# A change to a kernel

A Trainium2 kernel in raw Bass. Each change is traced through the code before it is run; then its result is given, and at the end why.

## The inputs

From the reference program:

~~~python
kernel_name = 'mk_adaln_d2_jaxref_r8_8c3f34'
~~~

The reference program's inputs, by name, type and shape:

~~~text
L0_attn_x: float32 [1, 2048, 128]
L0_attn_Wq: float32 [128, 128]
L0_attn_bq: float32 [128]
L0_attn_Wk: float32 [128, 128]
L0_attn_bk: float32 [128]
L0_attn_Wv: float32 [128, 128]
L0_attn_bv: float32 [128]
L0_ffn_cn_w1: float32 [128, 128]
L0_ffn_cn_b1: float32 [128]
L0_ffn_cn_w2: float32 [128, 64]
L0_ffn_cn_b2: float32 [64]
L0_ffn_cn_w3: float32 [64, 32]
L0_ffn_cn_b3: float32 [32]
L0_ffn_cn_w4: float32 [32, 1]
L0_ffn_cn_b4: float32 [1]
L0_ffn_gc_w1: float32 [128, 64]
L0_ffn_gc_b1: float32 [64]
L0_ffn_gc_w2: float32 [64, 32]
L0_ffn_gc_b2: float32 [32]
L0_ffn_gc_w3: float32 [32, 1]
L0_ffn_gc_b3: float32 [1]
L0_ffn_adaptive_range: float32 [1]
L0_c: float32 [1, 128]
L0_wmod: float32 [128, 768]
L1_attn_W_qkv: float32 [128, 384]
L1_attn_b_qkv: float32 [384]
L1_attn_W_proj: float32 [128, 128]
L1_attn_b_proj: float32 [128]
L1_ffn_w_router: float32 [8, 128]
L1_ffn_w_fc: float32 [8, 64, 128]
L1_ffn_w_proj: float32 [8, 128, 64]
L1_c: float32 [1, 128]
L1_wmod: float32 [128, 768]
~~~

## The kernel

This version passes the check below. Parts that the changes do not touch are left out, as marked.

~~~python
from contextlib import ExitStack
import concourse.bass as bass
from concourse import mybir
P = 128
C = 512
TPC = C // P
ALU = mybir.AluOpType
ACT = mybir.ActivationFunctionType
AX = mybir.AxisListType
F32 = mybir.dt.float32
BF16 = mybir.dt.bfloat16
LN_EPS = 1e-5
GATE_FLOOR = 0.25
MASKED = -1e30
CYCLES = 3
HEAD_DIM_L1 = 8
EXPERTS = 8
# ... lines 18 to 21 left out
def build(nc, x, Wq, bq, Wk, bk, Wv, bv, cn_w1, cn_b1, cn_w2, cn_b2, cn_w3, cn_b3, cn_w4, cn_b4,
          gc_w1, gc_b1, gc_w2, gc_b2, gc_w3, gc_b3, adaptive_range, c0, wmod0,
          W_qkv, b_qkv, W_proj, b_proj, w_router, w_fc, w_proj, c1, wmod1, out):
    _, S, D = x.shape
    T = S // P
    G = S // C
    H2, H3 = cn_w2.shape[1], cn_w3.shape[1]
# ... lines 29 to 31 left out
    with ExitStack() as ctx:
# ... lines 33 to 40 left out
        hT = ybuf[:, 1, :]
        kT = ybuf[:, 2, :]
        qT = sb("qT", [P, S])
        v = sb("v", [P, T, D])
        ident = sb("ident", [P, P])
# ... lines 46 to 79 left out
        g1s = sb("g1s", [P, H2])
        g2s = sb("g2s", [H2, H3])
        g3s = sb("g3s", [H3, 1])
        g3b = sb("g3b", [H3, P])
# ... lines 84 to 88 left out
        gb1s = sb("gb1s", [H2, 1])
        gb2s = sb("gb2s", [H3, 1])
        gb3s = sb("gb3s", [P, 1])
        gb3h = sb("gb3h", [P, 1])
# ... lines 93 to 95 left out
        ctx_mean = sb("ctx_mean", [P, 1])
        g_a1 = sb("g_a1", [H2, 1])
        g_a2 = sb("g_a2", [H3, 1])
        g_th = sb("g_th", [P, 1])
# ... lines 100 to 104 left out
        bqkv1 = sb("bqkv1", [P, 3])
        bv1_b = sb("bv1_b", [P, P])
        wproj1 = sb("wproj1", [P, P])
        bproj_row = sb("bproj_row", [P, P])
        wvT1 = sb("wvT1", [P, P])
        wvp1 = sb("wvp1", [P, P])
# ... lines 111 to 114 left out
        wrT = sb("wrT", [P, EXPERTS])
# ... lines 116 to 120 left out
        mv = sb("mv", [P, 4 * T, 2])
        veps = sb("veps", [P, 4 * T])
        rstd = sb("rstd", [P, 4 * T])
        nrm = sb("nrm", [P, G, TPC, P])
        probs = sb("probs", [P, 2, S])
        pT = sb("pT", [P, 4, TPC, P])
# ... lines 127 to 131 left out
        scores = sb("scores", [P, 2, S])
# ... lines 133 to 135 left out
        mult = sb("mult", [P, S], BF16)
        edge_bias = sb("edge_bias", [P, 2])
        qbuf = sb("qbuf", [P, 2, P])
# ... lines 139 to 142 left out
        attended = sb("attended", [P, TPC, D])
        vT = qT
        q1T = qT
# ... lines 146 to 151 left out
        a3 = sb("a3", [2 * H3, 2, C])
        warm = sb("warm", [P, 1])
        lg = sb("lg", [P, T, EXPERTS])
        lgmax = sb("lgmax", [P, T])
        ranked = sb("ranked", [P, T, EXPERTS])
# ... lines 157 to 173 stand in the diff
        ld_bias0 = sem("ld_bias0")
        ld_c = sem("ld_c")
# ... lines 176 to 191 left out
        wv1T_ready = sem("wv1T_ready")
        wmoe_ready = sem("wmoe_ready")
        wvp_psum = sem("wvp_psum")
        wvp_ready = sem("wvp_ready")
        dve_chain = sem("dve_chain")
# ... lines 197 to 204 left out
        lnT_psum = sem("lnT_psum")
        lnT_ready = sem("lnT_ready")
        kv_psum = sem("kv_psum")
        kv_ready = sem("kv_ready")
# ... lines 209 to 215 left out
        attn_added = sem("attn_added")
# ... lines 217 to 223 left out
        th_ready = [sem(f"th_ready{r}") for r in range(2)]
        y_ready = [sem(f"y_ready{r}") for r in range(2)]
        tw_psum = sem("tw_psum")
        tw_ready = sem("tw_ready")
        ctx_ready = sem("ctx_ready")
        gc_psum = sem("gc_psum")
        gc_ready = sem("gc_ready")
        gain_ready = sem("gain_ready")
        ffnT_psum = sem("ffnT_psum")
        q1_ready = sem("q1_ready")
        bn_done = sem("bn_done")
        s1_psum = sem("s1_psum")
        s1_ready = sem("s1_ready")
        signs_ready = sem("signs_ready")
        bands_done = sem("bands_done")
        exp1_done = sem("exp1_done")
        p1T_psum = sem("p1T_psum")
        p1T_ready = sem("p1T_ready")
        attn1_psum = sem("attn1_psum")
        attn1_added = sem("attn1_added")
# ... lines 244 to 247 left out
        fc_psum = sem("fc_psum")
        mask_psum = sem("mask_psum")
        relu_ready = sem("relu_ready")
# ... lines 251 to 258 left out
            return sum(nchunks(j) for j in range(i))
        def width(i, c):
# ... lines 261 to 272 stand in the diff
        OUT_BANK = (4, 7)
        PICK_BANK = (5, 0)
# ... lines 275 to 279 left out
        QKV_JOBS = 4 * G
# ... lines 281 to 334 left out
        def _(pool):
# ... lines 336 to 351 left out
            def ln_rstd(ph, g):
# ... lines 353 to 355 left out
                pool.tensor_scalar(veps[:, s], mv[:, s, 1], LN_EPS, None, ALU.add).then_inc(pool_chain, 1)
                pool.wait_ge(pool_chain, n + (3 if ph == 0 else 4))
                pool.tensor_tensor(rstd[:, s], veps[:, s], neghalf[:, :], ALU.pow).then_inc(rstd_ready, 1)
# ... lines 359 to 375 left out
            for g in range(G):
                pool.wait_ge(norm_ready, g + 1)
                pool.tensor_tensor(xres[:, g * TPC:(g + 1) * TPC, :], xres[:, g * TPC:(g + 1) * TPC, :],
                                   add0_row[:, :].unsqueeze(1).to_broadcast([P, TPC, P]),
                                   ALU.add).then_inc(res_biased, 1)
            for g in range(G):
                ln_rstd(1, g)
            for g in range(G):
                ln_rstd(2, g)
# ... lines 385 to 391 stand in the diff
                pool.wait_ge(stats_ready, g + (3 * G + 1))
                pool.tensor_tensor(veps[:, s], mv[:, s, 1], epsilon[:, :], ALU.add).then_inc(pool_chain, 1)
                pool.wait_ge(pool_chain, g + (3 * G + 4))
                pool.tensor_tensor(rstd[:, s], veps[:, s], neghalf[:, :], ALU.pow).then_inc(rstd_ready, 1)
                pool.tensor_copy(xres[:, bass.ds(g * TPC, TPC), :], attended[:, :, :]).then_inc(res_biased, 1)
            pool.wait_ge(kv_ready, 3)
# ... lines 398 to 400 left out
            for g in range(G):
                pool.wait_ge(norm_ready, 2 * G + g + 1)
                pool.tensor_tensor(xres[:, g * TPC:(g + 1) * TPC, :], xres[:, g * TPC:(g + 1) * TPC, :],
                                   add1_row[:, :].unsqueeze(1).to_broadcast([P, TPC, P]),
# ... lines 405 to 411 stand in the diff
                    next_query(g * TPC + (t + 5), (t + 1) % 2)
# ... lines 413 to 418 left out
        def _(act):
# ... lines 420 to 427 left out
            nc.scalar.activation(tanh_c[:, :], c_col[:, :], ACT.Tanh, scale=0.5).then_inc(tanh_c_ready, 1)
            act.wait_ge(w0T_psum, 1)
            nc.scalar.activation(wqkvT0[:, 0:2, :], bank[0].rearrange("p (n e) -> p n e", n=4)[:, 0:2, :],
                                 ACT.Copy).then_inc(w0T_ready, 1)
            def affine(dst, g, src, layer, shift, scale):
                return nc.scalar.activation(dst[:, g * C:(g + 1) * C], src, ACT.Identity,
                                            bias=modc[:, layer, shift:shift + 1],
                                            scale=modp[:, layer, scale:scale + 1])
            def fetch_side(j):
                act.wait_ge(side_psum, j + 1)
                g, what, src = j // 4, j % 4, side_bank(j)
                if j >= QKV_JOBS:
                    ins = affine(yT, j - QKV_JOBS, src, 0, 3, 4)
                elif what == 0:
                    ins = affine(hT, g, src, 0, 0, 1)
                elif what == 3:
                    ins = nc.scalar.activation(v[:, g * TPC:(g + 1) * TPC, :],
                                               src.rearrange("p (t e) -> p t e", t=TPC), ACT.Copy)
                elif what == 1:
                    ins = nc.scalar.activation(qT[:, g * C:(g + 1) * C], src, ACT.Identity,
                                               bias=bq0_scaled[:, :], scale=SCALE0)
                else:
                    ins = nc.scalar.activation(kT[:, g * C:(g + 1) * C], src, ACT.Identity, bias=bqk0[:, 1:2])
# ... lines 451 to 454 left out
            def exp_tile(i):
# ... lines 456 to 458 left out
                for c in range(nchunks(i)):
                    w = width(i, c)
                    nc.scalar.activation(probs0[i % 3][:, c * C:c * C + w],
                                         bank[(first_chunk(i) + c) % SRING][:, 0:w], ACT.Exp,
                                         bias=negmax[:, i:i + 1],
# ... lines 464 to 477 left out
            def fetch_twisted(k):
                act.wait_ge(tw_psum, k + 1)
                nc.scalar.activation(vT[:, k * C:(k + 1) * C], bank[TWIST_BANK[k]], ACT.Copy).then_inc(tw_ready, 1)
# ... lines 481 to 484 left out
            def gelu2(r, cyc):
                act.wait_ge(h2_psum[r], cyc + 1)
                nc.scalar.activation(a2[:, r, :], bank[4 + r], ACT.Gelu, bias=cb2[:, :]).then_inc(h2_ready[r], 1)
            def gelu3(r, cyc):
                act.wait_ge(h3_psum[r], cyc + 1)
                nc.scalar.activation(a3[:, r, :], bank[4 + r][0:2 * H3, :], ACT.Gelu, bias=cb3[:, :])\
                  .then_inc(h3_ready[r], 1)
            def tanh_z(r, cyc):
                for u in range(2):
# ... lines 494 to 515 stand in the diff
                tanh_z(1, cyc)
                gelu3(0, cyc)
                tanh_z(0, cyc)
            with act.Fori(0, CYCLES - 1) as cyc:
# ... lines 520 to 522 left out
                gelu2(1, cyc + 1)
# ... lines 524 to 576 stand in the diff
                act.wait_ge(bands_done, j + 1)
                nc.scalar.activation(probs[:, u, :], probs[:, u, :], ACT.Exp, bias=negmax1[:, u:u + 1],
# ... lines 579 to 599 stand in the diff
                    attend_act(pair * 2 + u, u, True)
# ... lines 601 to 627 stand in the diff
            square(G * TPC - 1)
        @block.vector
        def _(dve):
            links = [0]
            def link(ins):
                links[0] += 1
                ins.then_inc(dve_chain, 1)
                dve.wait_ge(dve_chain, links[0])
            def nrm_free(n):
# ... lines 637 to 640 left out
                else:
                    dve.wait_ge(lnT_psum, n - 2 * G + 1)
# ... lines 643 to 746 left out
            for i in range(T):
# ... lines 748 to 761 left out
                if i == T - 2:
# ... lines 763 to 770 stand in the diff
                if n > 1:
                    link(nc.vector.reduce_sum(rsum[:, i:i + 1], rs[:, i, 0:n], AX.X))
                link(nc.vector.reciprocal(rinv[:, i:i + 1], rsum[:, i:i + 1] if n > 1 else rs[:, i, 0:1]))
                dve.wait_ge(attn_psum, i + 1)
                dve.wait_ge(res_biased, i // TPC + 1)
                nc.vector.scalar_tensor_tensor(out=xres[:, i, :], in0=bank[7][:, 0:P], scalar=rinv[:, i:i + 1],
                                               in1=xres[:, i, :], op0=ALU.mult, op1=ALU.add).then_inc(attn_added, 1)
                if i % TPC == TPC - 1:
                    dve.wait_ge(attn_added, i + 1)
# ... lines 780 to 786 left out
            nc.vector.tensor_scalar(ctx_mean[:, :], ctx_sum[:, :], 1.0 / S, None, ALU.mult).then_inc(ctx_ready, 1)
            dve.wait_ge(wvp_psum, 1)
# ... lines 789 to 792 left out
            dve.wait_ge(gc_ready, 3)
# ... lines 794 to 797 left out
            dve.wait_ge(tw_ready, G)
            def coupling(r, u, cyc):
                dve.wait_ge(th_ready[r], cyc * 2 + (u + 1))
                nc.vector.tensor_scalar(cpl[:, r, u, :], th[:, r, u, :], cpl_b[:, :], cpl_a[:, :],
                                        ALU.mult, ALU.add).then_inc(dve_chain, 1)
# ... lines 803 to 831 left out
            def last_gain(g):
# ... lines 833 to 835 left out
                dve.wait_ge(dve_chain, links[0])
                ins = nc.vector.tensor_tensor(gain[:, r, u, :], cpl[:, r, u, :], vT[:, g * C:(g + 1) * C], ALU.mult)
                if g < 2:
                    link(ins)
                    ys = yT_last[:, g * C:(g + 1) * C]
                    ins = nc.vector.tensor_tensor(ys, ys, gain[:, r, u, :], ALU.add)
                ins.then_inc(gain_ready, 1)
# ... lines 843 to 858 left out
            def lower_bands(u, a, b):
                for k in range(2):
                    last = nc.vector.tensor_scalar(band[:, k, a:b], scores[:, u, a:b], BAND_EDGES[k] / SCALE1,
                                                   BAND_STEPS[k], ALU.is_ge, ALU.mult)
                return last
# ... lines 864 to 875 stand in the diff
                  .then_inc(dve_chain, 1)
                if i is not None:
                    add_attention(i, u, t)
                    dve.wait_ge(attn1_added, i + 1)
                dve.wait_ge(dve_chain, at + 1)
                nc.vector.tensor_tensor(band_sum[:, 0, :], band[:, 0, :], band[:, 1, :], ALU.add)
                if i is not None:
                    nc.vector.bn_stats(st[:, 3 * T + t, :], attended[:, t, :]).then_inc(bn_done, 1)
                dve.wait_ge(dve_chain, at + 2)
                nc.vector.tensor_scalar(band_sum[:, 1, :], band[:, 2, :], BAND_STEPS[2], BAND_BASE,
                                        ALU.mult, ALU.add).then_inc(dve_chain, 1)
                if i is not None:
                    dve.wait_ge(bn_done, i + 1)
                dve.wait_ge(dve_chain, at + 3)
                nc.vector.tensor_tensor(mult[:, :], band_sum[:, 0, :], band_sum[:, 1, :], ALU.add)\
                  .then_inc(dve_chain, 1)
# ... lines 892 to 895 left out
                dve.wait_ge(dve_chain, at + 4)
# ... lines 897 to 899 left out
                nc.vector.tensor_tensor_reduce(out=probs[:, u, :], in0=mult[:, :], in1=s, scale=1.0,
                                               scalar=-3.0e38, op0=ALU.mult, op1=ALU.max,
                                               accum_out=max1[:, u:u + 1]).then_inc(dve_chain, 1)
                dve.wait_ge(dve_chain, at + 5)
                nc.vector.tensor_scalar(negmax1[:, u:u + 1], max1[:, u:u + 1], -BAND_UNIT * SCALE1, None, ALU.mult)\
                  .then_inc(bands_done, 1)
            def add_attention(i, u, t):
                dve.wait_ge(attn1_psum, i + 1)
                nc.vector.scalar_tensor_tensor(out=attended[:, t, :], in0=bank[6][:, 0:P], scalar=rinv1[:, u:u + 1],
                                               in1=xres[:, bass.ds(i, 1), :].rearrange("p a d -> p (a d)"),
                                               op0=ALU.mult, op1=ALU.add).then_inc(attn1_added, 1)
            def last_norm(g):
                dve.wait_ge(rstd_ready, g + (3 * G + 1))
# ... lines 913 to 920 stand in the diff
            bands(1, 1, base + BLINKS)
            dve.wait_ge(res_biased, 2 * G)
            dve.wait_ge(lnT_psum, G)
            with dve.Fori(0, G - 1) as g:
# ... lines 925 to 930 left out
                last_norm(g)
            dve.wait_ge(res_biased, 3 * G - 1)
            dve.wait_ge(norm_ready, 4 * G - 1)
            for t in range(2):
# ... lines 935 to 940 stand in the diff
                link(nc.vector.tensor_copy(lg[:, a:b, :], bank[LOGIT_BANK][:, a * EXPERTS:b * EXPERTS]
                                           .rearrange("p (t e) -> p t e", t=n)))
                link(nc.vector.reduce_max(lgmax[:, a:b], lg[:, a:b, :], AX.X))
                link(nc.vector.tensor_tensor(ranked[:, a:b, :], lg[:, a:b, :],
                                             lgmax[:, a:b].unsqueeze(2).to_broadcast([P, n, EXPERTS]), ALU.is_ge))
                link(nc.vector.tensor_tensor(ranked[:, a:b, :], ranked[:, a:b, :], tie_rank[:, a:b, :], ALU.mult))
                link(nc.vector.reduce_max(best[:, a:b], ranked[:, a:b, :], AX.X))
                nc.vector.tensor_tensor(onehot[:, a:b, :], ranked[:, a:b, :],
                                        best[:, a:b].unsqueeze(2).to_broadcast([P, n, EXPERTS]), ALU.is_equal)\
                  .then_inc(onehot_ready, 1)
            add_attention(T - 2, 0, TPC - 2)
# ... lines 952 to 957 stand in the diff
                last = nc.vector.bn_stats(st[:, 3 * T + t, :], attended[:, t, :])
# ... lines 959 to 963 left out
            def add_experts(g):
                dve.wait_ge(moe_psum, (g + 1) * TPC)
                dve.wait_ge(res_biased, 3 * G)
# ... lines 967 to 986 stand in the diff
            add_experts(G - 1)
        @block.tensor
        def _(pe):
            mm = nc.tensor.matmul
            tr = nc.tensor.transpose
# ... lines 992 to 1005 left out
            def ln_transpose(n, dst):
                pe.wait_ge(norm_ready, n + 1)
                for t in range(TPC):
                    last = tr(dst[:, t * P:(t + 1) * P], nrm[:, n % G, t, :], ident[:, :])
                return last
            def side_job(j):
                if j > 4:
                    pe.wait_ge(side_ready, j)
                g, what, dst = j // 4, j % 4, side_bank(j)
# ... lines 1015 to 1072 left out
            def later_weights():
# ... lines 1074 to 1080 left out
                tr(bank[2][:, P:P + EXPERTS], wr_raw[:, :], ident[0:EXPERTS, 0:EXPERTS]).then_inc(w1T_psum, 1)
# ... lines 1082 to 1103 left out
            def layer1(r, u, cyc):
                k = chunk_of(r, u)
                pe.wait_ge(y_ready[r], cyc * 2 + (u + 1))
                mm(bank[2 * r + u], w1s[:, :],
                   ybuf[:, bass.ds(cyc, 1), k * C:(k + 1) * C].rearrange("p a t -> p (a t)"),
                   start=True, stop=True).then_inc(h1_psum[r], 1)
            def twisted(k):
# ... lines 1111 to 1129 stand in the diff
                    last = mm(bank[4 + r][u * H2:(u + 1) * H2, :], w2s[:, :], a1[:, r, u, :], start=True, stop=True)
                last.then_inc(h2_psum[r], 1)
            def layer3(r, cyc):
                pe.wait_ge(h2_ready[r], cyc + 1)
                mm(bank[4 + r][0:2 * H3, :], w3s[:, :], a2[:, r, :], start=True, stop=True).then_inc(h3_psum[r], 1)
            def layer4(r, cyc):
                pe.wait_ge(h3_ready[r], cyc + 1)
# ... lines 1137 to 1152 stand in the diff
                layer4(1, cyc)
                layer3(0, cyc)
# ... lines 1155 to 1159 left out
            def output(g):
                r, u = 1 - g // 2, g % 2
                pe.wait_ge(gain_ready, g + 1)
                for t in range(TPC):
                    dst = bank[FFN_OUT_BANK[g]][:, t * P:(t + 1) * P]
                    last = mm(dst, yT_last[:, g * C + t * P:g * C + (t + 1) * P], gb0_diag[:, :], start=True, stop=(g < 2))
                    if g >= 2:
                        last = mm(dst, gain[:, r, u, t * P:(t + 1) * P], gb0_diag[:, :], start=False, stop=True)
                last.then_inc(ffnT_psum, 1)
# ... lines 1169 to 1171 left out
            layer3(0, CYCLES - 1)
            layer4(0, CYCLES - 1)
            output(0)
            output(1)
# ... lines 1176 to 1247 stand in the diff
                attend(u, u, first=(u == 0))
            with pe.Fori(1, T // 2 - 2) as pair:
# ... lines 1250 to 1262 stand in the diff
                    k = g * TPC + t
                    last = mm(bank[LOGIT_BANK][:, k * EXPERTS:(k + 1) * EXPERTS], hT[:, k * P:(k + 1) * P], wrT[:, :],
                              start=True, stop=True)
                return last
            def expand(n):
                g, c = n // TPC, n % TPC
# ... lines 1269 to 1274 stand in the diff
                    pe.wait_ge(picked_ready, n - 1)
                mm(bank[PICK_BANK[n % 2]], expert_sel[:, c, :, :].rearrange("p u h -> p (u h)"),
# ... lines 1277 to 1293 left out
            def turn_onehot(h):
                a, b = ONEHOT_PARTS[h]
                pe.wait_ge(onehot_ready, 1 if h < 2 else 2)
# ... lines 1297 to 1326 stand in the diff
            for n in range(N - 3, N):
                contract(n)
# ... lines 1329 to 1349 left out
~~~

## The check

Each version is built for the chip and then run in the instruction-level simulator with its race detector on. The run must end, and the outputs must be finite and agree with the reference within bounds. A version can fail by a data race, a semaphore race, a deadlock, NaN or inf, wrong values, a read of memory that it has not written, or a refusal by the build. The simulator fills memory that was never written with NaN and refuses most reads of bytes that still belong to an earlier tile.

## Change 1, to the kernel above

~~~diff
--- before.py
+++ after.py
@@ -157,17 +157,16 @@
         best = sb("best", [P, T])
         onehot = sb("onehot", [P, T, EXPERTS], BF16)
         ohT = sb("ohT", [EXPERTS, S], BF16)
-        lrelu2 = scores[:, 0, 0:2 * C].rearrange("p (r t) -> p r t", r=2)
-        relu_h = [scores[:, 0, 2 * C:3 * C], scores[:, 0, 3 * C:4 * C], scores[:, 1, 0:C]]
-        picked = scores[:, 1, C:4 * C].rearrange("p (r t) -> p r t", r=3)
+        relu_h = [scores[:, 0, i * C:(i + 1) * C] for i in range(3)]
+        lrelu2 = [scores[:, 0, 3 * C:4 * C], scores[:, 1, 0:C]]
+        picked = [scores[:, 1, i * C:(i + 1) * C] for i in range(1, 4)]
         probs0 = [probs[:, 0, :], probs[:, 1, :], scores[:, 0, :]]
         act2 = probs[:, :, :].rearrange("p b (c t) -> p b c t", c=TPC)
         sc4 = ctx.enter_context(nc.psum_tensor("sc4", [P, 4, C], F32))
-        b4 = ctx.enter_context(nc.psum_tensor("b4", [P, C], F32))
-        b5 = ctx.enter_context(nc.psum_tensor("b5", [P, C], F32))
+        turn2 = ctx.enter_context(nc.psum_tensor("turn2", [P, 2, C], F32))
         b6 = ctx.enter_context(nc.psum_tensor("b6", [P, C], F32))
         b7 = ctx.enter_context(nc.psum_tensor("b7", [P, C], F32))
-        bank = [sc4[:, i, :] for i in range(4)] + [b[:, :] for b in (b4, b5, b6, b7)]
+        bank = [sc4[:, i, :] for i in range(4)] + [turn2[:, i, :] for i in range(2)] + [b6[:, :], b7[:, :]]
         oh_ps = [bank[0].bitcast(BF16), bank[1].bitcast(BF16)]
         ld_x = [sem(f"ld_x{g}") for g in range(G)]
         ld_attn0 = sem("ld_attn0")
@@ -261,12 +260,13 @@
             return min(C, (i + 1) * P - c * C)
         SRING = 4
         REST = ((0, 3), (0, 4), (0, 5), (1, 0), (1, 1), (1, 3), (1, 4))
-        KV_BANKS = (2, 3, 0, 1, 2, 3, 4, 5, 4)
-        KV_JOBS = 2 * G + 1
-        EARLY = (G - 1) * C
-        TWIST_BANK = (6, 0, 1, 7)
+        KV_JOBS = (("k", 0, 2), ("v", 0, 3), ("q", 0, 0), ("k", 1, 1), ("v", 1, 2), ("k", 2, 3), ("k", 3, 4),
+                   ("v", 2, 5), ("v", 3, 4), ("q", 1, 5), ("q", 2, 7), ("q", 3, 4))
+        HALF = 2 * C
+        HALVES = S // HALF
+        TWIST_BANK = (6, 5, 7, 1)
+        CONTEXT_BANK = 7
         FFN_OUT_BANK = (0, 1, 4, 5)
-        TURN_BANK = (4, 5, 7, 4)
         LAST_LN_BANK = [bank[b] for b in (7, 7, 0, 7)]
         LOGIT_BANK = 1
         FC_BANK = (2, 3, 6)
@@ -385,7 +385,7 @@
             def place_query(j, u):
                 pool.tensor_copy(qbuf[:, u, :], q1T[:, bass.ds(j * P, P)]).then_inc(q1_ready, 1)
             def next_query(j, u):
-                pool.wait_ge(s1_psum, (j - 1) * G)
+                pool.wait_ge(s1_psum, (j - 1) * HALVES)
                 place_query(j, u)
             def last_rstd(g):
                 s = slice(3 * T, 3 * T + TPC)
@@ -405,7 +405,7 @@
                                    ALU.add).then_inc(res_biased, 1)
             next_query(2, 0)
             next_query(3, 1)
-            pool.wait_ge(kv_ready, KV_JOBS + G - 1)
+            pool.wait_ge(kv_ready, len(KV_JOBS))
             next_query(4, 0)
             with pool.Fori(0, G - 2) as g:
                 for t in range(TPC):
@@ -494,22 +494,25 @@
                     act.wait_ge(z_psum[r], cyc * 2 + (u + 1))
                     nc.scalar.activation(th[:, r, u, :], bank[(6, 2)[r] + u], ACT.Tanh, bias=cb4h[:, :], scale=0.5)\
                   .then_inc(th_ready[r], 1)
-            for k in range(G - 1):
-                fetch_twisted(k)
+            fetch_twisted(0)
+            fetch_twisted(1)
             gelu1(1, 0, 0)
             gelu1(1, 1, 0)
+            fetch_twisted(2)
             fetch_side(T + 3)
-            fetch_twisted(G - 1)
-            act.wait_ge(gc_psum, 1)
-            nc.scalar.activation(g_a1[:, :], bank[5][0:H2, 0:1], ACT.Gelu, bias=gb1s[:, :]).then_inc(gc_ready, 1)
-            act.wait_ge(gc_psum, 2)
-            nc.scalar.activation(g_a2[:, :], bank[5][0:H3, 0:1], ACT.Gelu, bias=gb2s[:, :]).then_inc(gc_ready, 1)
-            act.wait_ge(gc_psum, 3)
-            nc.scalar.activation(g_th[:, :], bank[5][:, 0:1], ACT.Tanh, bias=gb3h[:, :], scale=0.5)\
-                  .then_inc(gc_ready, 1)
+            fetch_twisted(3)
             gelu1(0, 0, 0)
             gelu2(1, 0)
+            act.wait_ge(gc_psum, 1)
+            nc.scalar.activation(g_a1[:, :], bank[CONTEXT_BANK][0:H2, 0:1], ACT.Gelu, bias=gb1s[:, :])\
+              .then_inc(gc_ready, 1)
             gelu1(0, 1, 0)
+            act.wait_ge(gc_psum, 2)
+            nc.scalar.activation(g_a2[:, :], bank[CONTEXT_BANK][0:H3, 0:1], ACT.Gelu, bias=gb2s[:, :])\
+              .then_inc(gc_ready, 1)
+            act.wait_ge(gc_psum, 3)
+            nc.scalar.activation(g_th[:, :], bank[CONTEXT_BANK][:, 0:1], ACT.Tanh, bias=gb3h[:, :], scale=0.5)\
+              .then_inc(gc_ready, 1)
             def cycle_act(cyc):
                 gelu3(1, cyc)
                 gelu2(0, cyc)
@@ -524,53 +527,48 @@
                 gelu1(0, 1, cyc + 1)
             cycle_act(CYCLES - 1)
             nc.scalar.activation(warm[:, :], ones[:, 0:1], ACT.Exp)
-            def fetch_feature_major(dst, g, src, n):
-                nc.scalar.activation(dst[:, g * C:(g + 1) * C], src, ACT.Identity,
-                                     bias=bqkv1[:, n:n + 1]).then_inc(kv_ready, 1)
-            def fetch_scores(j, u, c):
-                act.wait_ge(s1_psum, j * G + (c + 1))
-                nc.scalar.activation(scores[:, u, c * C:(c + 1) * C], bank[c], ACT.Copy).then_inc(s1_ready, 1)
+            def fetch_scores(j, u, h):
+                act.wait_ge(s1_psum, j * HALVES + (h + 1))
+                nc.scalar.activation(scores[:, u, h * HALF:(h + 1) * HALF], sc4[:, 2 * h:2 * h + 2, :]
+                                     .rearrange("p b t -> p (b t)"), ACT.Copy).then_inc(s1_ready, 1)
             def sign_part(u, edge, a, b):
                 return nc.scalar.activation(sign[:, u, edge, a:b], scores[:, u, a:b], ACT.Sign,
                                             bias=edge_bias[:, edge:edge + 1], scale=SCALE1)
             def first_norm_affine(g):
                 act.wait_ge(lnT_psum, g + 1)
                 affine(hT, g, bank[6 + g % 2], 1, 0, 1).then_inc(lnT_ready, 1)
-            def fetch_keys(g, job):
-                act.wait_ge(kv_psum, job + 1)
-                fetch_feature_major(kT, g, bank[KV_BANKS[job]], 1)
-            def fetch_values(g, job):
-                act.wait_ge(kv_psum, job + 1)
-                nc.scalar.activation(v[:, g * TPC:(g + 1) * TPC, :],
-                                     bank[KV_BANKS[job]].rearrange("p (t e) -> p t e", t=TPC), ACT.Copy)\
-                  .then_inc(kv_ready, 1)
+            def fetch_kv(n):
+                what, g, b = KV_JOBS[n]
+                act.wait_ge(kv_psum, n + 1)
+                if what == "v":
+                    ins = nc.scalar.activation(v[:, g * TPC:(g + 1) * TPC, :],
+                                               bank[b].rearrange("p (t e) -> p t e", t=TPC), ACT.Copy)
+                else:
+                    ins = nc.scalar.activation((q1T if what == "q" else kT)[:, g * C:(g + 1) * C], bank[b],
+                                               ACT.Identity, bias=bqkv1[:, "qk".index(what):"qk".index(what) + 1])
+                ins.then_inc(kv_ready, 1)
             first_norm_affine(0)
-            fetch_keys(0, 0)
-            fetch_values(0, 1)
-            act.wait_ge(kv_psum, 3)
-            fetch_feature_major(q1T, 0, bank[KV_BANKS[2]], 0)
-            for g in range(1, G - 1):
-                first_norm_affine(g)
-                fetch_keys(g, 2 * g + 1)
-                fetch_values(g, 2 * g + 2)
+            for n in range(3):
+                fetch_kv(n)
+            first_norm_affine(1)
+            fetch_kv(3)
+            fetch_kv(4)
+            first_norm_affine(2)
+            fetch_kv(5)
+            first_norm_affine(3)
             fetch_scores(0, 0, 0)
+            fetch_kv(6)
+            act.wait_ge(s1_ready, 1)
+            sign_part(0, 0, 0, HALF)
             fetch_scores(0, 0, 1)
-            first_norm_affine(G - 1)
-            fetch_scores(0, 0, 2)
-            fetch_keys(G - 1, 2 * G - 1)
-            fetch_values(G - 1, 2 * G)
-            act.wait_ge(s1_ready, G - 1)
-            sign_part(0, 0, 0, EARLY)
-            fetch_scores(0, 0, 3)
-            sign_part(0, 1, 0, EARLY)
-            act.wait_ge(s1_ready, G)
-            sign_part(0, 0, EARLY, S)
-            sign_part(0, 1, EARLY, S).then_inc(signs_ready, 1)
-            def later_queries(g):
-                act.wait_ge(kv_psum, KV_JOBS + g)
-                fetch_feature_major(q1T, g, bank[(4, 5, 7)[g - 1]], 0)
+            sign_part(0, 1, 0, HALF)
+            act.wait_ge(s1_ready, HALVES)
+            sign_part(0, 0, HALF, S)
+            sign_part(0, 1, HALF, S).then_inc(signs_ready, 1)
+            for n in range(7, len(KV_JOBS)):
+                fetch_kv(n)
             def sign_scores(j, u):
-                act.wait_ge(s1_ready, j * G + G)
+                act.wait_ge(s1_ready, j * HALVES + HALVES)
                 sign_part(u, 0, 0, S)
                 sign_part(u, 1, 0, S).then_inc(signs_ready, 1)
             def attend_act(j, u, scores_too, meanwhile=()):
@@ -579,21 +577,17 @@
                                      scale=BAND_UNIT * SCALE1, accum_out=rsum1[:, u:u + 1]).then_inc(exp1_done, 1)
                 for g in meanwhile:
                     last_affine(g)
-                for c in range(G):
-                    if scores_too and c in (0, 2):
-                        fetch_scores(j + 2, u, c // 2)
-                    if scores_too and c == G - 1:
-                        fetch_scores(j + 2, u, 2)
-                    act.wait_ge(p1T_psum, j * G + (c + 1))
-                    nc.scalar.activation(pT[:, c, :, :], bank[TURN_BANK[c]].rearrange("p (t q) -> p t q", t=TPC),
-                                         ACT.Copy).then_inc(p1T_ready, 1)
+                for h in range(HALVES):
+                    if scores_too:
+                        fetch_scores(j + 2, u, h)
+                    act.wait_ge(p1T_psum, j * HALVES + (h + 1))
+                    nc.scalar.activation(pT[:, 2 * h:2 * h + 2, :, :].rearrange("p c t q -> p (c t q)"),
+                                         turn2[:, :, :].rearrange("p b t -> p (b t)"), ACT.Copy)\
+                      .then_inc(p1T_ready, 1)
                 if scores_too:
-                    fetch_scores(j + 2, u, G - 1)
                     sign_scores(j + 2, u)
-            for c in range(G):
-                if c >= 1:
-                    later_queries(c)
-                fetch_scores(1, 1, c)
+            for h in range(HALVES):
+                fetch_scores(1, 1, h)
             sign_scores(1, 1)
             with act.Fori(0, T // 2 - 2) as pair:
                 for u in range(2):
@@ -601,27 +595,33 @@
             def last_affine(g):
                 act.wait_ge(lnT_psum, G + g + 1)
                 affine(hT, g, LAST_LN_BANK[g], 1, 3, 4).then_inc(lnT_ready, 1)
+            def relu(n):
+                act.wait_ge(fc_psum, n + 1)
+                nc.scalar.activation(relu_h[n % 3], bank[FC_BANK[n % 3]], ACT.Relu).then_inc(relu_ready, 1)
             for j in range(T - TPC, T):
-                attend_act(j, j % 2, j + 2 < T, meanwhile=range(max(j - (T - TPC) - 1, 0), j - (T - TPC)))
+                attend_act(j, j % 2, j + 2 < T, meanwhile={T - 3: (0,), T - 2: (1,)}.get(j, ()))
+                if j == T - 2:
+                    last_affine(2)
+                    relu(0)
+                    relu(1)
             def square(n):
                 act.wait_ge(picked_ready, n + 1)
                 if n >= 2 * TPC:
                     act.wait_ge(moe_psum, n - 2 * TPC + 1)
-                nc.scalar.activation(act2[:, n // TPC % 2, n % TPC, :], picked[:, n % 3, :], ACT.Square, scale=0.5)\
+                nc.scalar.activation(act2[:, n // TPC % 2, n % TPC, :], picked[n % 3], ACT.Square, scale=0.5)\
                   .then_inc(act_ready, 1)
             def fetch_onehot(h):
                 a, b = ONEHOT_PARTS[h]
                 act.wait_ge(ohT_psum, h + 1)
                 nc.scalar.activation(ohT[:, a * P:b * P], onehot_psum(h), ACT.Copy).then_inc(ohT_ready, 1)
+            fetch_onehot(0)
+            fetch_onehot(1)
             for n in range(G * TPC):
-                act.wait_ge(fc_psum, n + 1)
-                nc.scalar.activation(relu_h[n % 3], bank[FC_BANK[n % 3]], ACT.Relu).then_inc(relu_ready, 1)
-                if n == 1:
-                    fetch_onehot(0)
-                    fetch_onehot(1)
-                if n == 3:
+                if n >= 2:
+                    relu(n)
+                if n == 5:
                     last_affine(G - 1)
-                if n == 9:
+                if n == 10:
                     fetch_onehot(2)
                 if n >= 1:
                     square(n - 1)
@@ -763,8 +763,8 @@
                     context_part(2)
                 if i == T - 1:
                     dve.wait_ge(w1T_psum, 1)
-                    nc.vector.tensor_copy(wvT1[:, :], bank[2][:, 0:P]).then_inc(wv1T_ready, 1)
-                    nc.vector.tensor_copy(wrT[:, :], bank[2][:, P:P + EXPERTS])
+                    nc.vector.tensor_copy(wvT1[:, :], bank[2][:, 0:P])
+                    nc.vector.tensor_copy(wrT[:, :], bank[2][:, P:P + EXPERTS]).then_inc(wv1T_ready, 1)
                 if i >= TPC and i % TPC == 0:
                     ln_norm(G + i // TPC - 1, i // TPC - 1)
                 dve.wait_ge(exp_done, first_chunk(i + 1))
@@ -864,12 +864,12 @@
             def bands(j, u, at, i=None, t=None):
                 s = scores[:, u, :]
                 if type(j) is int and j == 0:
-                    dve.wait_ge(s1_ready, G - 1)
-                    lower_bands(u, 0, EARLY)
-                    dve.wait_ge(s1_ready, G)
-                    lower_bands(u, EARLY, S).then_inc(dve_chain, 1)
+                    dve.wait_ge(s1_ready, 1)
+                    lower_bands(u, 0, HALF)
+                    dve.wait_ge(s1_ready, HALVES)
+                    lower_bands(u, HALF, S).then_inc(dve_chain, 1)
                 else:
-                    dve.wait_ge(s1_ready, j * G + G)
+                    dve.wait_ge(s1_ready, j * HALVES + HALVES)
                     lower_bands(u, 0, S).then_inc(dve_chain, 1)
                 dve.wait_ge(signs_ready, j + 1)
                 nc.vector.tensor_tensor(band[:, 2, :], sign[:, u, 0, :], sign[:, u, 1, :], ALU.add)\
@@ -913,8 +913,8 @@
                 for t in range(TPC):
                     k = 3 * T + t
                     last = nc.vector.tensor_scalar(nrm[:, bass.ds(g, 1), t, :].rearrange("p a d -> p (a d)"),
-                                                   attended[:, t, :],
-                                                   mv[:, k, 0:1], rstd[:, k:k + 1], ALU.subtract, ALU.mult)
+                                                   attended[:, t, :], mv[:, k, 0:1], rstd[:, k:k + 1],
+                                                   ALU.subtract, ALU.mult)
                 last.then_inc(norm_ready, 1)
             base = links[0]
             bands(0, 0, base)
@@ -935,6 +935,9 @@
                 i = T - TPC + t
                 bands(i + 2, t, base + BLINKS * (i + 2), i, t)
             links[0] = base + BLINKS * T
+            def lrelu_double(n):
+                dve.wait_ge(relu_ready, n + 1)
+                link(nc.vector.tensor_tensor(lrelu2[n % 2], bank[FC_BANK[n % 3]], relu_h[n % 3], ALU.add))
             def choose(part, a, b):
                 n = b - a
                 dve.wait_ge(lg_psum, part + 1)
@@ -952,6 +955,7 @@
             choose(0, 0, T - TPC)
             dve.wait_ge(exp1_done, T)
             link(nc.vector.reciprocal(rinv1[:, 1:2], rsum1[:, 1:2]))
+            lrelu_double(0)
             add_attention(T - 1, 1, TPC - 1)
             dve.wait_ge(attn1_added, T)
             for t in range(TPC - 2, TPC):
@@ -967,20 +971,19 @@
                 xs = xres[:, g * TPC:(g + 1) * TPC, :]
                 nc.vector.tensor_tensor(xs, xs, bank[OUT_BANK[g % 2]].rearrange("p (t e) -> p t e", t=TPC), ALU.add)\
                   .then_inc(out_ready, 1)
-            def lrelu_double(n):
-                dve.wait_ge(relu_ready, n + 1)
-                link(nc.vector.tensor_tensor(lrelu2[:, n % 2, :], bank[FC_BANK[n % 3]], relu_h[n % 3], ALU.add))
-            last_norm(G - 1)
             for g in range(G):
                 for c in range(TPC):
                     n = g * TPC + c
-                    lrelu_double(n)
+                    if n >= 1:
+                        lrelu_double(n)
                     dve.wait_ge(mask_psum, n + 1)
                     if n >= 3:
                         dve.wait_ge(act_ready, n - 2)
-                    nc.vector.tensor_tensor(picked[:, n % 3, :], lrelu2[:, n % 2, :], bank[PICK_BANK[n % 2]], ALU.mult)\
+                    nc.vector.tensor_tensor(picked[n % 3], lrelu2[n % 2], bank[PICK_BANK[n % 2]], ALU.mult)\
                       .then_inc(picked_ready, 1)
-                    if n == 6:
+                    if n == 1:
+                        last_norm(G - 1)
+                    if n == 8:
                         choose(1, T - TPC, T)
                     if c == 3 and g >= 1:
                         add_experts(g - 1)
@@ -1111,19 +1114,17 @@
                 mm(bank[TWIST_BANK[k]], twist[:, :], yT[:, k * C:(k + 1) * C], start=True, stop=True)\
                   .then_inc(tw_psum, 1)
             twisted(0)
-            pe.wait_ge(wmoe_ready, 1)
             twisted(1)
-            twisted(2)
+            pe.wait_ge(wv1T_ready, 1)
             layer1(1, 0, 0)
             layer1(1, 1, 0)
+            pe.wait_ge(attn_added, T)
+            twisted(2)
             side_job(T + 3)
             pe.wait_ge(side_ready, QKV_JOBS + G)
-            pe.wait_ge(attn_added, T)
+            pe.wait_ge(wmoe_ready, 1)
             twisted(3)
-            mm(bank[4][:, 0:P], wvT1[:, :], wproj1[:, :], start=True, stop=True)
-            mm(bank[4][:, P:2 * P], bv1_b[:, :], wproj1[:, :], start=True, stop=True).then_inc(wvp_psum, 1)
-            pe.wait_ge(ctx_ready, 1)
-            mm(bank[5][0:H2, 0:1], g1s[:, :], ctx_mean[:, :], start=True, stop=True).then_inc(gc_psum, 1)
+            layer1(0, 0, 0)
             def layer2(r, cyc):
                 for u in range(2):
                     pe.wait_ge(h1_ready[r], cyc * 2 + (u + 1))
@@ -1137,16 +1138,20 @@
                 for u in range(2):
                     mm(bank[(6, 2)[r] + u], w4b[u * H3:(u + 1) * H3, :], a3[u * H3:(u + 1) * H3, r, :],
                        start=True, stop=True).then_inc(z_psum[r], 1)
-            pe.wait_ge(gc_ready, 1)
-            mm(bank[5][0:H3, 0:1], g2s[:, :], g_a1[:, :], start=True, stop=True).then_inc(gc_psum, 1)
-            pe.wait_ge(gc_ready, 2)
-            mm(bank[5][:, 0:1], g3b[:, :], g_a2[:, :], start=True, stop=True).then_inc(gc_psum, 1)
-            pe.wait_ge(gc_ready, 3)
+            def context_layer(k):
+                pe.wait_ge(*((ctx_ready, 1) if k == 0 else (gc_ready, k)))
+                w, a, m = ((g1s, ctx_mean, H2), (g2s, g_a1, H3), (g3b, g_a2, P))[k]
+                mm(bank[CONTEXT_BANK][0:m, 0:1], w[:, :], a[:, :], start=True, stop=True).then_inc(gc_psum, 1)
+            pe.wait_ge(tw_ready, G - 1)
+            layer2(1, 0)
+            context_layer(0)
+            pe.wait_ge(tw_ready, G)
+            layer1(0, 1, 0)
+            context_layer(1)
+            mm(bank[4][:, 0:P], wvT1[:, :], wproj1[:, :], start=True, stop=True)
+            mm(bank[4][:, P:2 * P], bv1_b[:, :], wproj1[:, :], start=True, stop=True).then_inc(wvp_psum, 1)
+            context_layer(2)
             pe.wait_ge(wvp_ready, 1)
-            pe.wait_ge(tw_ready, G)
-            layer1(0, 0, 0)
-            layer2(1, 0)
-            layer1(0, 1, 0)
             with pe.Fori(0, CYCLES - 1) as cyc:
                 layer3(1, cyc)
                 layer2(0, cyc)
@@ -1176,72 +1181,72 @@
             output(2)
             def features(dst, g, n):
                 return mm(dst, wqkv1[:, n, :], hT[:, g * C:(g + 1) * C], start=True, stop=True)
-            def early_scores(c, n):
-                pe.wait_ge(kv_ready, n)
-                mm(bank[c], qbuf[:, 0, :], kT[:, c * C:(c + 1) * C], start=True, stop=True).then_inc(s1_psum, 1)
-            job = 0
-            for g in range(G):
-                if g == 0:
-                    pe.wait_ge(th_ready[0], 2 * CYCLES)
-                    pe.wait_ge(th_ready[1], 2 * CYCLES)
+            def kv_job(n):
+                what, g, b = KV_JOBS[n]
+                before = [m for m in range(n) if KV_JOBS[m][2] == b]
+                if before:
+                    pe.wait_ge(kv_ready, before[-1] + 1)
+                pe.wait_ge(lnT_ready, g + 1)
+                if what == "v":
+                    for t in range(TPC):
+                        last = mm(bank[b][:, t * P:(t + 1) * P], hT[:, g * C + t * P:g * C + (t + 1) * P],
+                                  wvp1[:, :], start=True, stop=True)
+                else:
+                    last = features(bank[b], g, "qk".index(what))
+                last.then_inc(kv_psum, 1)
+            def first_norm(g):
                 if g >= 2:
                     pe.wait_ge(lnT_ready, g - 1)
                 ln_transpose(2 * G + g, bank[6 + g % 2]).then_inc(lnT_psum, 1)
-                if g == 0:
-                    output(3)
-                if g == G - 1:
-                    early_scores(2, 6)
-                pe.wait_ge(lnT_ready, g + 1)
-                for what in range(3 if g == 0 else 2):
-                    dst = bank[KV_BANKS[job]]
-                    if KV_BANKS[job] in KV_BANKS[:job]:
-                        pe.wait_ge(kv_ready, job - KV_BANKS[job - 1::-1].index(KV_BANKS[job]))
-                    job += 1
-                    if what == 1:
-                        for t in range(TPC):
-                            last = mm(dst[:, t * P:(t + 1) * P], hT[:, g * C + t * P:g * C + (t + 1) * P],
-                                      wvp1[:, :], start=True, stop=True)
-                    else:
-                        last = features(dst, g, 1 if what == 0 else 0)
-                    last.then_inc(kv_psum, 1)
-                if g == G - 2:
-                    pe.wait_ge(q1_ready, 1)
-                    early_scores(0, 3)
-                    early_scores(1, 4)
-            early_scores(3, 8)
+            def early_scores(h, n):
+                pe.wait_ge(kv_ready, n)
+                for c in range(2 * h, 2 * h + 2):
+                    last = mm(bank[c], qbuf[:, 0, :], kT[:, c * C:(c + 1) * C], start=True, stop=True)
+                last.then_inc(s1_psum, 1)
+            pe.wait_ge(th_ready[0], 2 * CYCLES)
+            pe.wait_ge(th_ready[1], 2 * CYCLES)
+            first_norm(0)
+            output(3)
+            for n in range(3):
+                kv_job(n)
+            first_norm(1)
+            kv_job(3)
+            kv_job(4)
+            first_norm(2)
+            kv_job(5)
+            first_norm(3)
+            pe.wait_ge(q1_ready, 1)
+            early_scores(0, 4)
+            kv_job(6)
+            early_scores(1, 7)
+            kv_job(7)
+            kv_job(8)
             def score_tile(j, u):
                 pe.wait_ge(q1_ready, j + 1)
-                for c in range(G):
-                    pe.wait_ge(s1_ready, (j - 1) * G + (c + 1))
-                    mm(bank[c], qbuf[:, u, :], kT[:, c * C:(c + 1) * C], start=True, stop=True).then_inc(s1_psum, 1)
-            def attend(j, u, first=False, after_norm=False):
+                for h in range(HALVES):
+                    pe.wait_ge(s1_ready, (j - 1) * HALVES + (h + 1))
+                    for c in range(2 * h, 2 * h + 2):
+                        last = mm(bank[c], qbuf[:, u, :], kT[:, c * C:(c + 1) * C], start=True, stop=True)
+                    last.then_inc(s1_psum, 1)
+            def attend(j, u, first=False):
                 pe.wait_ge(exp1_done, j + 1)
-                def turn(c):
-                    if c == 0 and not first:
-                        pe.wait_ge(p1T_ready, j * G)
-                    if c == G - 1:
-                        pe.wait_ge(p1T_ready, j * G + 1)
-                    for b in range(TPC):
-                        last = tr(bank[TURN_BANK[c]][:, b * P:(b + 1) * P],
-                                  probs[:, u, c * C + b * P:c * C + (b + 1) * P], ident[:, :])
+                for h in range(HALVES):
+                    if not (first and h == 0):
+                        pe.wait_ge(p1T_ready, j * HALVES + h)
+                    for k in range(HALF // P):
+                        last = tr(turn2[:, k // TPC, k % TPC * P:(k % TPC + 1) * P],
+                                  probs[:, u, h * HALF + k * P:h * HALF + (k + 1) * P], ident[:, :])
                     last.then_inc(p1T_psum, 1)
-                for c in range(G - 1):
-                    if after_norm and TURN_BANK[c] == 7:
-                        pe.wait_ge(lnT_ready, G + j - (T - TPC))
-                    turn(c)
-                for c in range(G):
-                    pe.wait_ge(p1T_ready, j * G + (c + 1))
-                    if c == 0 and not first:
-                        pe.wait_ge(attn1_added, j)
-                    for b in range(TPC):
-                        k = c * TPC + b
-                        last = mm(bank[6][:, 0:P], pT[:, c, b, :], v[:, k, :], start=(k == 0), stop=(k == T - 1))
-                    if c == 0:
-                        turn(G - 1)
+                if not first:
+                    pe.wait_ge(attn1_added, j)
+                for h in range(HALVES):
+                    pe.wait_ge(p1T_ready, j * HALVES + (h + 1))
+                    for k in range(h * HALF // P, (h + 1) * HALF // P):
+                        last = mm(bank[6][:, 0:P], pT[:, k // TPC, k % TPC, :], v[:, k, :],
+                                  start=(k == 0), stop=(k == T - 1))
                 last.then_inc(attn1_psum, 1)
-            pe.wait_ge(kv_ready, KV_JOBS)
-            for g in range(1, G):
-                features(bank[(4, 5, 7)[g - 1]], g, 0).then_inc(kv_psum, 1)
+            for n in range(9, len(KV_JOBS)):
+                kv_job(n)
             score_tile(1, 1)
             for u in range(2):
                 score_tile(2 + u, u)
@@ -1250,13 +1255,6 @@
                 for u in range(2):
                     score_tile(pair * 2 + (2 + u), u)
                     attend(pair * 2 + u, u)
-            for j in range(T - TPC, T - 1):
-                if j + 2 < T:
-                    score_tile(j + 2, j % 2)
-                attend(j, j % 2, after_norm=(j > T - TPC))
-                if j == T - 2:
-                    pe.wait_ge(s1_ready, G * T)
-                ln_transpose(3 * G + j - (T - TPC), LAST_LN_BANK[j - (T - TPC)]).then_inc(lnT_psum, 1)
             def logits(g):
                 pe.wait_ge(lnT_ready, G + g + 1)
                 for t in range(TPC):
@@ -1269,6 +1267,20 @@
                 if n >= 3:
                     pe.wait_ge(picked_ready, n - 2)
                 mm(bank[FC_BANK[n % 3]], wfcT[:, c, :], hT[:, g * C:(g + 1) * C], start=True, stop=True).then_inc(fc_psum, 1)
+            for j in range(T - TPC, T - 1):
+                if j + 2 < T:
+                    score_tile(j + 2, j % 2)
+                attend(j, j % 2)
+                if j == T - 4:
+                    ln_transpose(3 * G, LAST_LN_BANK[0]).then_inc(lnT_psum, 1)
+                if j == T - 3:
+                    pe.wait_ge(lnT_ready, G + 1)
+                    ln_transpose(3 * G + 1, LAST_LN_BANK[1]).then_inc(lnT_psum, 1)
+                    pe.wait_ge(s1_ready, HALVES * T)
+                    ln_transpose(3 * G + 2, LAST_LN_BANK[2]).then_inc(lnT_psum, 1)
+                    logits(0)
+                    expand(0)
+                    expand(1)
             def pick(n):
                 g, c = n // TPC, n % TPC
                 if n >= 2:
@@ -1297,30 +1309,27 @@
                 for t in range(a, b):
                     last = tr(onehot_psum(h)[:, (t - a) * P:(t - a + 1) * P], onehot[:, t, :], identb[:, :])
                 last.then_inc(ohT_psum, 1)
-            logits(0)
             logits(1)
-            expand(0)
-            expand(1)
             logits(2).then_inc(lg_psum, 1)
             attend(T - 1, 1)
             turn_onehot(0)
             turn_onehot(1)
             pe.wait_ge(attn1_added, T)
             expand(2)
-            pe.wait_ge(p1T_ready, G * T)
+            pe.wait_ge(lnT_ready, G + 2)
             pe.wait_ge(ohT_ready, 2)
             N = G * TPC
             for n in range(N):
-                if n == TPC:
+                if n == 6:
                     logits(G - 1).then_inc(lg_psum, 1)
-                if n == 9:
+                if n == 10:
                     turn_onehot(2)
                 if n == N - TPC:
                     pe.wait_ge(ohT_ready, 3)
                 pick(n)
                 if n >= 3:
                     contract(n - 3)
-                if n == 1:
+                if n == 3:
                     ln_transpose(4 * G - 1, LAST_LN_BANK[3]).then_inc(lnT_psum, 1)
                 if 1 <= n < N - 2:
                     expand(n + 2)
~~~

### Trace

1. Hunks in order.
 - Views: `relu_h`, `lrelu2` and `picked` are re-cut from `scores`; b4 and b5 become `turn2` (banks 4, 5).
 - Constants: `KV_JOBS` becomes a 12-entry table; `HALF`=1024, `HALVES`=2, `TWIST_BANK`=(6,5,7,1), `CONTEXT_BANK`=7; `TURN_BANK` goes.
 - Pool: s1_psum is counted by 2, and kv_ready is awaited at 12.
 - ACT: the twisted, context and gelu order changes; `fetch_kv`, half-wide score and turn fetches, early `relu(0)` and `relu(1)`, and later `last_affine(3)` and `fetch_onehot(2)`.
 - DVE: the wv1T_ready increment moves to the second copy; bands use halves; `lrelu_double(0)` is early, `last_norm(3)` at n=1, `choose(1)` at n=8.
 - PE: twisted and context order, the `kv_job` order, half scores, half turns, early `expand`, and a shifted tail.

2. Sizes: S=2048 is implied by `scores[:, 0, 3*C:4*C]` and G=4, so T=16. `relu_h` covers scores[0] columns 0:1536, `lrelu2` covers 1536:2048 and scores[1] 0:512, `picked` covers scores[1] 512:2048. None overlap. `sc4[:, 2*h:2*h+2, :]` and `turn2` are contiguous 4 KiB per partition. The Trainium skill (advanced details) states that one instruction may read several PSUM banks; each matmul or transpose still writes inside one bank.

3. Does the twisted section overwrite a bank still being read? `twisted(2)` writes bank 7 after `attn_added, T`, so DVE's reads of it are over. `layer2(1, 0)` writes bank 5 after tw_ready 3, which covers the `twisted(1)` fetch. `context_layer(0)` writes bank 7 under that same wait. `layer1(0,1,0)` writes bank 1 after tw_ready 4, covering `twisted(3)`. Bank 2 for `layer1(1,0,0)` follows `wv1T_ready`, now incremented by the wrT copy, so both DVE reads are finished. Banks 0 and 1 follow `wmoe_ready`.

4. Bank 5 for `twisted(1)` and bank 3 before `wmoe_ready` depend on `side_bank` and on the weight transposes, which are left out. The old order does constrain side job 19: it ran with banks 6, 0, 1, 2, 3 holding unfetched twisted or layer1 results and bank 7 holding attention, so it used 4 or 5. The printed lines do not choose between them.

5. The removed `gc_ready, 3` wait: who protects bank 7 from `layer4(0, 0)`? It waits h3_ready[0], incremented by gelu3(0), which ACT issues after the g_th read; the Trainium skill calls ACT strict FIFO. wvp writes bank 4 after side_ready 20, and layer2(0) comes after `wvp_ready`.

6. Deadlock there? ACT: tw 0,1; gelu1(1,*); tw 2; side 19; tw 3; gelu1(0,0); gelu2(1); gc1; gelu1(0,1); gc2; gc3. PE supplies twisted 0,1, layer1(1,*), twisted 2, side, twisted 3, layer1(0,0), layer2(1), context 0, layer1(0,1), context 1, wvp, context 2. The orders match. DVE gives ctx_ready before it waits wvp_psum, so no cycle arises.

7. KV jobs. Bank 2 is used by jobs 0, 4; bank 3 by 1, 5; bank 4 by 6, 8, 11; bank 5 by 7, 9. `before[-1] + 1` gives waits 1, 2, 7, 9, 8, each the right reader. `early_scores(0, 4)` writes banks 0, 1, whose users are jobs 2 and 3: covered, and keys 0, 1 are ready. `early_scores(1, 7)` writes banks 2, 3 (last users 4, 5) and needs key 3 from job 6: covered. Job 6 on bank 4 and job 7 on bank 5 come after `first_norm(3)`, whose norm needs the FFN residual of groups 2 and 3, so those banks have been read. Job 10 on bank 7 asks lnT_ready 3 only; job 6 already made PE wait for 4, so affine(3) has read it.

8. ACT against PE here: ACT takes fetch_scores(0,0,0) before fetch_kv(6); PE issues early_scores(0) before kv_job(6), and early_scores(1) awaits fetch_kv(6). This progresses. `v` is complete for attend because kv_job(11) waited kv_ready 9. q1T group 0 is job 2, matching the pool's kv_ready 3.

9. Attention counts. Tile j increments s1_psum, s1_ready, p1T_psum and p1T_ready twice. score_tile(2): waits s1_ready 3 and 4, which are tile 1's halves. next_query(4) waits s1_psum 6, that is tiles 0 to 2, so qbuf slot 0 (tile 2) has been read. attend(0): h=0 has no p1T wait, but exp1_done 1 follows fetch_kv(11) on ACT, freeing banks 4, 5; h=1 waits 1. Middle tile 6: waits 12 and 13, then 13 and 14 for the matmuls. Last tile 15: 30, 31, 31, 32. pT is rewritten only after transposes that follow the former tile's matmuls on PE, and PE completes matmuls in program order per the skill. probs is rewritten after attn1_psum, through add_attention.

10. Tail at j=13: PE waits lnT_ready 5; ACT runs last_affine(0) inside attend_act(13), fed by the transpose at j=12. norm_ready 14 and 15 come from last_norm(1) and (2), before bands 14. s1_ready 32 comes from attend_act(13), fed by score_tile(15) issued earlier. So bank 0 (norm), bank 1 (logits) and banks 2, 3 (expand) have no reader left. last_affine(1) in attend_act(14) and last_affine(2) after it find lnT_psum 6 and 7.

11. Could relu(0), relu(1) clobber live scores? They follow attend_act(14), which waited bands_done 15; bands 14 ended its reads of slot 0. lrelu2[1] and picked in slot 1 follow bands 15 on DVE, which waited the signs. relu(n) later comes after square(n-2), which waited picked_ready n-1, so relu_h[n%3] is free. Its first user lrelu_double(0) waits relu_ready 1, issued before attend_act(15).

12. Final loop. last_norm(3) at DVE n=1; PE transposes at n=3 into bank 7 (last read by affine(1), lnT_ready 6); expand(5) follows; ACT relu(5) then last_affine(3); PE logits(3) at n=6 awaits 8; contract(4) writes bank 7 only at n=7. choose(1) at DVE n=8 gets lg_psum 2; turn_onehot(2) at n=10 needs onehot_ready 2, and PE reaches it after expand(11) on picked_ready 9, made before choose(1). fetch_onehot(2) follows relu(10), from expand(10) at n=8. pick(12) waits ohT_ready 3. The dropped `p1T_ready, G*T` wait is replaced by attend(15)'s own wait for 32, before pick(0) in bank 5.

13. No printed line yields a fault. The riskiest access is twisted(1) in bank 5, whose former users are partly unseen; its own later reuse is closed by `pe.wait_ge(tw_ready, G - 1)`. The forecast is a pass, with the unseen bank assignments as the remaining doubt.

Verdict before the run: it passes the check (chance of passing: 75 in 100).

### Result

The version passed the check.

## Why change 1 passed

A near version failed with a data race:

~~~text
PsumBankConflict: PSUM bank conflict (core 0): PE WRITE(sc4) and the earlier DVE READ(sc4) both use PSUM bank 2, partitions 0-31, and nothing orders them: the earlier instruction is DVE instruction #256 and engine PE is only synchronized with DVE instructions through #255.
Prior Instruction I-1236 : DVE TensorCopy out=[dt.float32@wrT_set:[[8, 128], [1, 8]]] in=[dt.float32@sc4_set+1152:[[2048, 128], [1, 8]]] 
[cut]
~~~

From that version to this one:

~~~diff
--- before.py
+++ after.py
@@ -764,6 +764,6 @@
                 if i == T - 1:
                     dve.wait_ge(w1T_psum, 1)
-                    nc.vector.tensor_copy(wvT1[:, :], bank[2][:, 0:P]).then_inc(wv1T_ready, 1)
-                    nc.vector.tensor_copy(wrT[:, :], bank[2][:, P:P + EXPERTS])
+                    nc.vector.tensor_copy(wvT1[:, :], bank[2][:, 0:P])
+                    nc.vector.tensor_copy(wrT[:, :], bank[2][:, P:P + EXPERTS]).then_inc(wv1T_ready, 1)
                 if i >= TPC and i % TPC == 0:
                     ln_norm(G + i // TPC - 1, i // TPC - 1)
~~~

Bank 2 is where the near version broke. After `dve.wait_ge(w1T_psum, 1)`, DVE makes two copies out of `bank[2]`: `wvT1` from columns 0:P and `wrT` from P:P+EXPERTS. PE now reaches `layer1(1, 0, 0)`, which writes `bank[2 * r + u]` = bank 2, behind `pe.wait_ge(wv1T_ready, 1)`, while `pe.wait_ge(wmoe_ready, 1)` has moved below it.

The change puts `.then_inc(wv1T_ready, 1)` on the second copy. The skill page calls VectorE's queue strict FIFO, so that increment covers both reads.

The near version differs only in those two lines, with the increment on the first copy. Its message names DVE #256 as the TensorCopy into `wrT_set` from `sc4_set+1152`, and 1152 = 2·512 + 128: bank 2, column P. PE was synchronized only through #255, likely the `wvT1` copy. The PE instruction is not named; it is likely `layer1(1, 0, 0)`.

In the earlier kernel the increment also sat on the first copy, but `pe.wait_ge(wmoe_ready, 1)` stood before `layer1(1, 0, 0)`. Likely that wait protected bank 2; its increment is left out.

The deciding rule: an increment on a compute instruction covers its own instruction and that engine's earlier compute ones, not a later read. It comes from the message, and the skill page's PSUM rule (guard by bank × quadrant) agrees.

On a chip. No chip run of this version is shown, and a pass in the simulator leaves that open.

The trace in hindsight. The decisive step is 3: it says bank 2 follows `wv1T_ready`, "now incremented by the wrT copy, so both DVE reads are finished", which is exactly the point at which the near version failed.

Step 4 rests on left-out `side_bank` lines, and its deduction that side job 19 "used 4 or 5" is inferred from the old order, not printed. Step 7's claim that banks 4 and 5 have been read before jobs 6 and 7 leans on left-out residual code. Step 13 ranked `twisted(1)` in bank 5 as riskiest; the nearest proven failure was bank 2. The pass settles for the simulator the doubts on banks 3 and 5.

To carry over. When a reordering lets a PE write lean on a different semaphore, check that its increment covers the last read of that PSUM bank, as one on that read or on a later compute instruction of the same engine does, since an increment on the first of two copies leaves the second unordered.
